# A change to a kernel

A Trainium2 kernel in raw Bass. Each change is traced through the code before it is run; then its result is given, and at the end why.

## The inputs

From the reference program:

~~~python
kernel_name = 'mk_lm_tower_d1_tok_ids256_r4_29c906'
~~~

The reference program's inputs, by name, type and shape:

~~~text
x: int32 [8, 512]
L0_tok_token_emb: float32 [8000, 64]
L0_tok_instr_emb: float32 [1024, 64]
L0_tok_arg_emb: float32 [1024, 64]
L0_tok_gamma: float32 [64]
L0_tok_beta: float32 [64]
L0_attn_Wcq: float32 [64, 96]
L0_attn_q_norm_w: float32 [96]
L0_attn_Wq_nope: float32 [96, 512]
L0_attn_Wq_rope: float32 [96, 1024]
L0_attn_Wckv: float32 [64, 32]
L0_attn_kv_norm_w: float32 [32]
L0_attn_Wk_nope: float32 [32, 512]
L0_attn_Wv: float32 [32, 512]
L0_attn_Wk_rope: float32 [64, 64]
L0_attn_W_imp: float32 [64, 1]
L0_attn_Wsel_k: float32 [64, 1536]
L0_attn_Wsel_v: float32 [64, 512]
L0_attn_Wwin_k: float32 [64, 1536]
L0_attn_Wwin_v: float32 [64, 512]
L0_attn_Wgate: float32 [64, 3]
L0_attn_Wproj: float32 [512, 64]
L0_ffn_router_w: float32 [8, 64]
L0_ffn_w1: float32 [8, 64, 64]
L0_ffn_b1: float32 [8, 64]
L0_ffn_w2: float32 [8, 64, 64]
L0_ffn_b2: float32 [8, 64]
~~~

## The kernel

This version passes the check below. Parts that the changes do not touch are left out, as marked.

~~~python
import concourse.bass as bass
from concourse import mybir
from contextlib import ExitStack
B, T, C = 8, 512, 64
P = 128
NT = T // P
TILES = B * NT
NH, NOPE, ROPE, VD = 16, 32, 64, 32
HD = NOPE + ROPE
CQ, CKV = 96, 32
KEEP = 128
QW = NOPE + ROPE + NOPE
LAT = CQ + CKV + ROPE
LATP = LAT + NOPE
NE = 8
NEXT_ID = 5
NEG = -3.0e38
PSCALE = 2.0 ** 15
K_ID, K_MASK, K_COS, K_SIN, K_IOTA, K_TRI, K_END = 0, 128, 384, 704, 1024, 1152, 1216
ARGS = ["x", "L0_tok_token_emb", "L0_tok_instr_emb", "L0_tok_arg_emb", "L0_tok_gamma", "L0_tok_beta",
        "L0_attn_Wcq", "L0_attn_q_norm_w", "L0_attn_Wq_nope", "L0_attn_Wq_rope", "L0_attn_Wckv",
        "L0_attn_kv_norm_w", "L0_attn_Wk_nope", "L0_attn_Wv", "L0_attn_Wk_rope", "L0_attn_W_imp",
        "L0_attn_Wsel_k", "L0_attn_Wsel_v", "L0_attn_Wwin_k", "L0_attn_Wwin_v", "L0_attn_Wgate",
        "L0_attn_Wproj", "L0_ffn_router_w", "L0_ffn_w1", "L0_ffn_b1", "L0_ffn_w2", "L0_ffn_b2"]
def tower(nc, d, out):
    fp32, bf16, fp16, i32 = mybir.dt.float32, mybir.dt.bfloat16, mybir.dt.float16, mybir.dt.int32
    ALU, ACT, AX = mybir.AluOpType, mybir.ActivationFunctionType, mybir.AxisListType
    ds = bass.ds
    ctx = ExitStack()
    with ctx:
        def sb(name, shape, dt=fp32):
            return ctx.enter_context(nc.sbuf_tensor(name, shape, dt))
        def ps(name, shape):
            return ctx.enter_context(nc.psum_tensor(name, shape, fp32))
        def sem(name):
            return ctx.enter_context(nc.semaphore(name))
        cst = sb("cst", [P, K_END])
        ident = cst[:, K_ID:K_ID + P]
# ... lines 39 to 52 left out
        o_b = sb("o_b", [P, NT, NH * VD])
# ... lines 54 to 61 left out
        wvs = sb("wvs", [C, NH * VD])
        wproj = sb("wproj", [P, 4, C])
        rwT = sb("rwT", [C, NE])
        w1 = sb("w1", [C, NE, C])
        w2 = sb("w2", [P, NE // 2, C])
        b1 = sb("b1", [P, NE // 2])
        b2 = sb("b2", [NE, C])
        pairsel = sb("pairsel", [NE, NE // 2, P])
        h_all = sb("h_all", [P, TILES * C])
        xn_all = sb("xn_all", [P, TILES * C])
        xnT_all = sb("xnT_all", [C, B * T])
        lat_all = sb("lat_all", [P, TILES, LATP])
        gl_all = sb("gl_all", [P, TILES, 3])
        gate_all = sb("gate_all", [P, B, 3])
        rankT = sb("rankT", [P, B, NT])
        cT_all = lat_all[0:NE].rearrange("p n c -> p (n c)")[:, 0:B * T]
        big = sb("big", [P, 3, TILES * C])
        cur = big[:, 0, :]
        scr = big[:, 1:3, :].rearrange("p a n -> p (a n)")
        st = sb("st", [P, 6, 2 * TILES])
        vall = sb("vall", [P, 9, NH * VD])
        oT = sb("oT", [P, 4, T])
# ... lines 84 to 89 left out
        lat_b = sb("lat_b", [P, NT, LATP])
# ... lines 91 to 101 left out
        NPR, NRT, NOB = 7 * P, 2 * 5 * ROPE, NT * 3 * VD
# ... lines 103 to 113 left out
        negm = [sb(f"negm{i}", [P, 3]) for i in range(2)]
        sums = [sb(f"sums{i}", [P, NT, 3]) for i in range(2)]
        rinv = sb("rinv", [P, NT, 3])
        coef = sb("coef", [P, NT, 3])
        osum = sb("osum", [P, NT, VD])
        hT = [vall[:, i, :] for i in range(4)]
        hs = [vall[:, 4 + i, :] for i in range(4)]
        cTb = vall[0:NE, 8, :]
        y1 = o_b[:, 0, 0:NT * C]
        y2 = [o_b[:, 1 + i, 0:NT * C] for i in range(2)]
        S = [ps(f"S{i}", [P, 1024]) for i in range(2)]
        PT = ps("PT", [P, 1024])
        O = ps("O", [P, 512])
        X = ps("X", [P, 512])
        s = {n: sem(n) for n in [
            "ld_x", "ld_cst", "ld_w", "ld_wimp", "ld_emb", "gathered", "kconst",
# ... lines 130 to 134 left out
            "ld_lat", "ld_xnT", "onehot_ready", "k1_moved",
            "v_psum", "v_act", "v_dve", "split_step", "v_split",
            "scores_ready", "max_ready", "probs_ready", "pT_psum", "pT_hi", "pT_sb", "pv_done", "comb_done",
            "coef_chain", "osum_part", "osum_done",
            "x_ready", "x_evac", "rope_tmp", "rope_q", "rope_k",
            "oT_psum", "oT_act", "oT_dve", "attn_psum", "h_done",
            "t2_psum", "t2_sb", "rl_psum", "rexp_in", "rexp_out", "comb_ready", "cT_psum", "cT_sb",
            "ffn_h", "ffn_gelu", "ffn_cb", "ffn_hs", "ffn_cTb", "ffn_y", "ffn_out1", "ffn_out", "stored"]}
        block = ctx.enter_context(nc.Block())
        class Chain:
            def __init__(self, eng, name):
                self.eng, self.sem, self.n = eng, s[name], 0
            def link(self, ins):
                ins.then_inc(self.sem, 1)
                self.n += 1
                self.eng.wait_ge(self.sem, self.n)
        VBANK = [S[0][:, 0:512], S[0][:, 512:1024], S[1][:, 0:512], S[1][:, 512:1024]]
        TBANK = [X[0:C, :], S[0][0:C, 0:512]]
        LEAD = ["cq", "k1", "sel", "qp0", "kp0", "qp1", "kp1", "qT0", "kT0", "sT0", "qT1"]
        NX = (NH - 2) * 5 + 2 + len(LEAD)
        def x_index(p, kind):
            return 5 * p + ["sT", "kT", "qp", "kp", "qT"].index(kind)
        def x_lead(kind):
            return LEAD.index(kind) - len(LEAD)
        def xbase(b):
            return b * NX + len(LEAD)
        def kblocks(t):
            return (t + 1) * P, KEEP, (P if t == 0 else 2 * P)
        @block.sync
        def _(sp):
            def ld(dst, src, name):
                sp.dma_start(dst, src).then_inc(s[name], 16)
            ld(xi[:], d["x"], "ld_x")
            ld(pos[:], d["c_pos"], "ld_x")
            ld(cst[:], d["c_cst"], "ld_cst")
            w = "ld_w"
            ld(wqn_raw[:], d["L0_attn_Wq_nope"], w)
            ld(wkn[:], d["L0_attn_Wk_nope"], w)
            ld(qw_col[:], d["L0_attn_q_norm_w"].rearrange("(p o) -> p o", o=1), w)
            ld(kvw_col[:], d["L0_attn_kv_norm_w"].rearrange("(p o) -> p o", o=1), w)
            ld(gamma_b[:], d["L0_tok_gamma"].partition_broadcast(P), w)
            ld(beta_b[:], d["L0_tok_beta"].partition_broadcast(P), w)
            ld(wlat[:, 0:CQ], d["L0_attn_Wcq"], w)
            ld(wlat[:, CQ:CQ + CKV], d["L0_attn_Wckv"], w)
            ld(wlat[:, CQ + CKV:LAT], d["L0_attn_Wk_rope"], w)
            ld(wlat[:, LAT:LAT + 3], d["L0_attn_Wgate"], w)
            ld(wq[:, :, NOPE:HD], d["L0_attn_Wq_rope"].rearrange("c (h r) -> c h r", h=NH), w)
            ld(wq[:, :, HD:QW], d["L0_attn_Wq_nope"].rearrange("c (h r) -> c h r", h=NH), w)
            ld(wv[:], d["L0_attn_Wv"], w)
            for dst, name in ((wkw, "L0_attn_Wwin_k"), (wks, "L0_attn_Wsel_k")):
                src = d[name].rearrange("c (h r) -> c h r", h=NH)
                ld(dst[:, :, 0:ROPE], src[:, :, NOPE:HD], w)
                ld(dst[:, :, ROPE:HD], src[:, :, 0:NOPE], w)
            ld(wvw[:], d["L0_attn_Wwin_v"], w)
            ld(wvs[:], d["L0_attn_Wsel_v"], w)
            ld(wproj[:], d["L0_attn_Wproj"].rearrange("(c p) n -> p c n", p=P), w)
            ld(rwT[:], d["c_rwT"], w)
            ld(w1[:], d["L0_ffn_w1"].rearrange("e i o -> i e o"), w)
            ld(w2[:], d["L0_ffn_w2"].rearrange("(c e) i o -> (e i) c o", e=2), w)
            ld(b1[:], d["c_b1T"], w)
            ld(b2[:], d["L0_ffn_b2"], w)
            ld(pairsel[:], d["c_pair"].rearrange("e (c m) -> e c m", c=NE // 2), w)
            sp.wait_ge(s["kconst"], 3)
            ld(wimp[:, B - 1:B], d["L0_attn_W_imp"], "ld_wimp")
            sp.wait_ge(s["phaseA"], 1)
            sp.wait_ge(s["xnT_sb"], B)
            def load_latents(b):
                sp.dma_start(lat_b[:], lat_all[:, ds(b * NT, NT), :]).then_inc(s["ld_lat"], 16)
                sp.dma_start(xn_b[:], xn_all[:, ds(b * NT * C, NT * C)].rearrange("p (t c) -> p t c", t=NT)).then_inc(s["ld_lat"], 16)
                sp.dma_start(rank_b[:], rankT[:, ds(b, 1), :].rearrange("p a t -> p (a t)")).then_inc(s["ld_lat"], 16)
            def load_rows(b):
                sp.dma_start(xnT_b[:], xnT_all[:, ds(b * T, T)]).then_inc(s["ld_xnT"], 16)
            load_latents(0)
            load_rows(0)
            with sp.Fori(0, B - 1) as b:
                sp.wait_ge(s["x_ready"], xbase(b) + x_lead("sel") + 1)
                load_latents(b + 1)
                sp.wait_ge(s["x_ready"], xbase(b) + x_index(NH - 3, "kp") + 1)
                load_rows(b + 1)
            out_v = out.rearrange("b (t p) c -> b p t c", p=P)
            with sp.Fori(0, B) as b:
                sp.wait_ge(s["ffn_out"], b + 1)
                sp.dma_start(out_v[ds(b, 1)].rearrange("a p t c -> (a p) t c"),
                             h_all[:, ds(b * NT * C, NT * C)].rearrange("p (t c) -> p t c", t=NT)).then_inc(s["stored"], 16)
            sp.wait_ge(s["stored"], 16 * B)
        @block.gpsimd
        def _(g):
# ... lines 222 to 225 left out
            for i in range(2):
                g.memset(kk[i][:, :, 0:NOPE], 0.0).then_inc(s["kconst"], 1)
            g.memset(lat_all[:, :, LAT:LATP], 0.0).then_inc(s["kconst"], 1)
            g.sem_inc(s["osum_done"], 2)
            g.wait_ge(s["idx_ready"], 1)
# ... lines 231 to 239 left out
            def rope(src, tmp, done, tiles, base_tmp):
                v = src[:, 0:tiles, NOPE:HD]
                g.tensor_tensor(tmp[:, 0, 0:tiles, :], v, cos5[:, 0:tiles, :], ALU.mult)
                g.tensor_tensor(tmp[:, 1, 0:tiles, :], v, sin5[:, 0:tiles, :], ALU.mult).then_inc(s["rope_tmp"], 1)
                g.wait_ge(s["rope_tmp"], base_tmp)
                hf = ROPE // 2
                g.tensor_tensor(src[:, 0:tiles, NOPE:NOPE + hf], tmp[:, 0, 0:tiles, 0:hf], tmp[:, 1, 0:tiles, hf:ROPE], ALU.subtract)
                g.tensor_tensor(src[:, 0:tiles, NOPE + hf:HD], tmp[:, 0, 0:tiles, hf:ROPE], tmp[:, 1, 0:tiles, 0:hf], ALU.add).then_inc(done, 1)
            def rope_q(par, b, hh, x):
                g.wait_ge(s["x_evac"], x + 2)
                rope(qs[par], rt[0], s["rope_q"], NT, b * (2 * NH) + hh * 2 + 1)
            def rope_k(par, b, hh, x):
                g.wait_ge(s["x_evac"], x + 2)
                rope(kk[par], rt[1], s["rope_k"], 5, b * (2 * NH) + hh * 2 + 2)
            def branch_sum(par, b, hh):
                g.wait_ge(s["comb_done"], b * NH + hh + 2)
                g.wait_ge(s["osum_done"], b * NH + hh + 2)
                g.tensor_tensor(osum[:], obr[par][:, :, 0, :], obr[par][:, :, 1, :], ALU.add).then_inc(s["osum_part"], 1)
                g.wait_ge(s["osum_part"], b * NH + hh + 1)
                g.tensor_tensor(o_b[:, :, ds(hh * VD, VD)], osum[:], obr[par][:, :, 2, :], ALU.add).then_inc(s["osum_done"], 1)
            def split_values(par, b, hh):
                H3 = (b * NH + hh) * 3
                V = vall[:, :, ds(hh * VD, VD)]
                g.tensor_copy(vh[par][:, 0], V).then_inc(s["split_step"], 1)
                g.wait_ge(s["split_step"], H3 + 1)
                g.nop(nofuse=True)
                g.tensor_tensor(v_rest[:], V, vh[par][:, 0], ALU.subtract).then_inc(s["split_step"], 1)
                g.wait_ge(s["split_step"], H3 + 2)
                g.nop(nofuse=True)
                g.tensor_copy(vh[par][:, 1], v_rest[:]).then_inc(s["split_step"], 1)
                g.wait_ge(s["split_step"], H3 + 3)
                g.tensor_tensor(vh[par][:, 2], v_rest[:], vh[par][:, 1], ALU.subtract).then_inc(s["v_split"], 1)
            def split_first(b):
                g.wait_ge(s["v_act"], b * 5 + 5)
                g.wait_ge(s["v_dve"], b * 4 + 4)
                g.nop(nofuse=True)
                split_values(0, b, 0)
# ... lines 277 to 281 left out
            def heads(b):
                with g.Fori(0, NH // 2 - 1) as hp:
                    for par in range(2):
                        split_values(1 - par, b, hp * 2 + (par + 1))
                        rope_q(par, b, hp * 2 + (par + 2), xbase(b) + hp * 10 + x_index(par, "qp"))
                        rope_k(par, b, hp * 2 + (par + 2), xbase(b) + hp * 10 + x_index(par, "kp"))
                        branch_sum(par, b, hp * 2 + par)
# ... lines 289 to 296 left out
                rope_k(1, b + 1, 1, xbase(b + 1) + x_lead("kp1"))
                split_first(b + 1)
            heads(B - 1)
            split_values(1, B - 1, NH - 1)
            branch_sum(0, B - 1, NH - 2)
            branch_sum(1, B - 1, NH - 1)
        @block.scalar
        def _(act):
            def copy(dst, src):
                return nc.scalar.activation(dst, src, ACT.Copy)
            act.sem_inc(s["x_evac"], 1)
            act.sem_inc(s["probs_ready"], 2)
            for k in range(2):
                act.wait_ge(s["var_ready"], k + 1)
                nc.scalar.activation(st[:, 1, 0:TILES], st[:, 0, 0:TILES], ACT.Sqrt).then_inc(s["std_ready"], 1)
            for b in range(B):
                act.wait_ge(s["xnT_psum"], b + 1)
                copy(xnT_all[:, b * T:(b + 1) * T], TBANK[b % 2]).then_inc(s["xnT_sb"], 1)
            act.wait_ge(s["var_ready"], 3)
            nc.scalar.activation(st[:, 1, :], st[:, 0, :], ACT.Sqrt).then_inc(s["std_ready"], 1)
            act.wait_ge(s["gexp_in"], 1)
            nc.scalar.activation(gate_all[:], gate_all[:], ACT.Exp).then_inc(s["gexp_out"], 1)
            def evac(dst, src, x):
                act.wait_ge(s["x_ready"], x + 1)
                copy(dst, src).then_inc(s["x_evac"], 1)
            def evac_q(par, x):
                evac(qs[par][:], X[:, 0:512].rearrange("p (t q) -> p t q", t=NT), x)
            def evac_k(par, x):
                evac(kk[par][:, :, NOPE:P], X[:, 0:5 * HD].rearrange("p (t q) -> p t q", t=5), x)
            def probs(u, t, b, U):
                n1, n2, n3 = kblocks(t)
                par, hp2 = u % 2, (u // 4) % 2
                act.wait_ge(s["max_ready"], U + 1)
                act.wait_ge(s["pT_psum"], U + 1)
                for k, (lo, n) in enumerate(((0, n1), (4 * P, n2), (5 * P, n3))):
                    last = nc.scalar.activation(pr[par][:, lo:lo + n], S[par][:, lo:lo + n], ACT.Exp,
                                                bias=negm[par][:, k:k + 1], accum_out=sums[hp2][:, t, k:k + 1])
                last.then_inc(s["probs_ready"], 1)
            def take_hi(u, t, U):
                par = u % 2
                n1, n2, n3 = kblocks(t)
                act.wait_ge(s["pT_psum"], U + 3)
                act.wait_ge(s["pv_done"], U + 1)
                for lo, n in ((0, n1), (4 * P, P + n3)):
                    nc.scalar.activation(pT[par][:, 0, lo:lo + n], PT[:, lo:lo + n], ACT.Copy, scale=PSCALE).then_inc(s["pT_hi"], 1)
            def turn(b, U, xb, p, last, nxt=None):
                for t in range(NT):
                    u = p * NT + t
# ... lines 345 to 374 left out
            def behind(b, nxt, U, first):
                def value(i):
                    act.wait_ge(s["v_psum"], b * 9 + i + 1)
                    copy(vall[:, i, :], VBANK[i % 4]).then_inc(s["v_act"], 1)
                def attended(c):
                    act.wait_ge(s["oT_psum"], (b - 1) * 4 + c + 1)
                    copy(oT[:, c, :], PT[:, 0:512]).then_inc(s["oT_act"], 1)
                value(0)
                evac(qT[0][:], X[:, 0:T], nxt + LEAD.index("qT0"))
# ... lines 384 to 401 left out
            def heads(b):
                with act.Fori(0, NH // 2 - 1) as hp:
                    for p in range(2):
                        turn(b, b * (NH * NT) + hp * 8 + p * NT, xbase(b) + hp * 10 + p * 5, p, 0)
            def last_heads(b, nxt):
                for p in range(2):
                    turn(b, b * (NH * NT) + (NH - 2 + p) * NT, xbase(b) + (NH - 2 + p) * 5, p, 1 + p, nxt)
# ... lines 409 to 415 left out
            for c in range(0, 4, 2):
                act.wait_ge(s["oT_psum"], (B - 1) * 4 + c + 1)
                copy(oT[:, c, :], PT[:, 0:512]).then_inc(s["oT_act"], 1)
            act.wait_ge(s["var_ready"], 4)
            nc.scalar.activation(st[:, 1, 0:TILES], st[:, 0, 0:TILES], ACT.Sqrt).then_inc(s["std_ready"], 1)
            for b in range(B):
                act.wait_ge(s["t2_psum"], b + 1)
                copy(xnT_all[:, b * T:(b + 1) * T], TBANK[b % 2]).then_inc(s["t2_sb"], 1)
            act.wait_ge(s["rexp_in"], 1)
            nc.scalar.activation(scr[:, 0:TILES * NE], scr[:, 0:TILES * NE], ACT.Exp).then_inc(s["rexp_out"], 1)
            for b in range(B):
                act.wait_ge(s["cT_psum"], b + 1)
                copy(cT_all[:, b * T:(b + 1) * T], [S[0], S[1]][b % 2][0:NE, 0:512]).then_inc(s["cT_sb"], 1)
            def experts(b, first):
                for c in range(4):
                    act.wait_ge(s["ffn_h"], b * 4 + c + 1)
                    act.wait_ge(s["ffn_hs"], b * 4 + c + 1)
                    nc.scalar.activation(hT[c], S[c // 2][:, (c % 2) * 512:(c % 2) * 512 + 512], ACT.Gelu,
                                         bias=b1[:, c:c + 1]).then_inc(s["ffn_gelu"], 1)
                if not first:
                    act.wait_ge(s["ffn_y"], b)
                copy(cTb, cT_all[:, ds(b * T, T)]).then_inc(s["ffn_cTb"], 1)
            experts(0, True)
            with act.Fori(0, B - 1) as b:
                experts(b + 1, False)
        @block.vector
        def _(dve):
            v = nc.vector
            ch = Chain(dve, "dve_chain")
            L = ch.link
            dve.sem_inc(s["comb_done"], 1)
            dve.sem_inc(s["pT_sb"], 1)
            dve.sem_inc(s["ffn_hs"], 4)
# ... lines 449 to 455 left out
            L(v.tensor_tensor_scan(lastst[:], onesr[:], segst[:], 0.0, ALU.mult, ALU.max))
            v.tensor_tensor(argsf[:], pos[:], lastst[:], ALU.subtract).then_inc(s["pos_ready"], 1)
            dve.wait_ge(s["posT"], 1)
            v.tensor_copy(idx[:], X[:, 0:3 * NT * B].rearrange("p (a t b) -> p a t b", a=3, t=NT)).then_inc(s["idx_ready"], 1)
            dve.wait_ge(s["ld_cst"], 16)
            v.tensor_copy(identb[:], ident)
            L(v.tensor_copy(maskb[:], cst[:, K_MASK:K_MASK + 2 * P]))
            dve.wait_ge(s["ld_w"], 16 * N_W)
            sm = float(HD) ** -0.5
            L(v.tensor_scalar(qw_col[:], qw_col[:], sm, None, ALU.mult))
# ... lines 466 to 468 left out
            v.tensor_scalar(wv[:], wv[:], kvw_col[:], None, ALU.mult)
            v.tensor_scalar(wlat[:, CQ + CKV:LAT], wlat[:, CQ + CKV:LAT], 1.0 / NH, None, ALU.mult).then_inc(s["wq_scaled"], 1)
            dve.wait_ge(s["wT_psum"], 1)
            v.tensor_copy(wqnT[:], S[0][:, 0:4 * CQ].rearrange("p (c q) -> p c q", c=4))
# ... lines 473 to 478 left out
            v.tensor_copy(wq[:, :, 0:NOPE], S[1][0:CQ, 0:512].rearrange("p (h q) -> p h q", h=NH)).then_inc(s["wabs_sb"], 1)
            def bc(ap, shape):
                return ap.to_broadcast(shape)
            def rsqrt(n, k):
                a, r, y, z = (st[:, i, 0:n] for i in (0, 1, 2, 3))
                dve.wait_ge(s["std_ready"], k)
                L(v.reciprocal(y, r))
                L(v.tensor_tensor(z, y, y, ALU.mult))
                L(v.tensor_tensor(z, z, a, ALU.mult))
                L(v.tensor_scalar(z, z, -0.5, 1.5, ALU.mult, ALU.add))
                L(v.tensor_tensor(y, y, z, ALU.mult))
# ... lines 490 to 565 left out
            def maxima(u, t, U):
                par = u % 2
                n1, n2, n3 = kblocks(t)
                dve.wait_ge(s["scores_ready"], U + 1)
                v.tensor_reduce(negm[par][:, 0:1], S[par][:, 0:n1], op=ALU.max, axis=AX.X, negate=True)
                v.tensor_reduce(negm[par][:, 1:2], S[par][:, 4 * P:4 * P + n2], op=ALU.max, axis=AX.X, negate=True)
                v.tensor_reduce(negm[par][:, 2:3], S[par][:, 5 * P:5 * P + n3], op=ALU.max, axis=AX.X, negate=True).then_inc(s["max_ready"], 1)
            def take_lo(u, t, U):
                par = u % 2
                n1, n2, n3 = kblocks(t)
                for k, (lo, n) in enumerate(((0, n1), (4 * P, P + n3))):
                    dve.wait_ge(s["pT_hi"], 2 * U + k + 1)
                    last = v.scalar_tensor_tensor(pT[par][:, 1, lo:lo + n], PT[:, lo:lo + n], PSCALE, pT[par][:, 0, lo:lo + n],
                                                  ALU.mult, ALU.subtract)
                last.then_inc(s["pT_sb"], 1)
            def combine(par, b, H):
                dve.wait_ge(s["probs_ready"], H * NT + 6)
                v.reciprocal(rinv[:], sums[par][:]).then_inc(s["coef_chain"], 1)
                dve.wait_ge(s["coef_chain"], H * 2 + 1)
                v.tensor_tensor(coef[:], rinv[:], bc(gate_all[:, ds(b, 1), :], [P, NT, 3]), ALU.mult).then_inc(s["coef_chain"], 1)
                dve.wait_ge(s["coef_chain"], H * 2 + 2)
                dve.wait_ge(s["osum_done"], H + 1)
                dve.wait_ge(s["pv_done"], H * NT + 6)
                v.tensor_tensor(obr[par][:].rearrange("p t k d -> p (t k) d"),
                                O[:, 0:NT * 3 * VD].rearrange("p (a d) -> p a d", d=VD),
                                bc(coef[:].rearrange("p t k -> p (t k)").unsqueeze(2), [P, NT * 3, VD]),
                                ALU.mult).then_inc(s["comb_done"], 1)
            def turn(b, H, p, last):
                U = H * NT
                for t in range(NT):
                    u = p * NT + t
                    if last < 2 or t < 1:
                        maxima(u + 3, (t + 3) % NT, U + t + 3)
                    if last < 2 or t < 3:
                        take_lo(u + 1, (t + 1) % NT, U + t + 1)
                combine(p, b, H)
            def mark_selected(b):
                dve.wait_ge(s["ld_lat"], b * 48 + 48)
                v.tensor_tensor(onehot[:], bc(iota_row.unsqueeze(1), [P, NT, KEEP]),
                                bc(rank_b[:].unsqueeze(2), [P, NT, KEEP]), ALU.is_equal).then_inc(s["onehot_ready"], 1)
            def attended(b, c):
                dve.wait_ge(s["oT_psum"], b * 4 + c + 1)
                v.tensor_copy(oT[:, c, :], PT[:, 512:1024]).then_inc(s["oT_dve"], 1)
            def residual(b):
                dve.wait_ge(s["attn_psum"], b + 1)
                hb = h_all[:, ds(b * (NT * C), NT * C)]
                v.tensor_tensor(hb, O[:, 0:NT * C], hb, ALU.add).then_inc(s["h_done"], 1)
            def behind(b, U, first):
                dve.wait_ge(s["x_evac"], xbase(b) + x_lead("k1") + 2)
                v.tensor_copy(k1T[:], k1n[:]).then_inc(s["k1_moved"], 1)
                for i in range(1, 9, 2):
                    dve.wait_ge(s["v_psum"], b * 9 + i + 1)
                    v.tensor_copy(vall[:, i, :], VBANK[i % 4]).then_inc(s["v_dve"], 1)
                if not first:
                    attended(b - 1, 1)
# ... lines 621 to 630 left out
            def heads(b):
                with dve.Fori(0, NH // 2 - 1) as hp:
                    turn(b, b * NH + hp * 2, 0, 0)
                    turn(b, b * NH + hp * 2 + 1, 1, 0)
# ... lines 635 to 646 left out
            dve.wait_ge(s["h_done"], B)
            layernorm(xn_all[:], h_all[:], 4).then_inc(s["xn_ready"], 1)
            n = TILES * NE
            e3 = scr[:, 0:n].rearrange("p (n e) -> p n e", e=NE)
            c3 = scr[:, n:2 * n].rearrange("p (n e) -> p n e", e=NE)
            big4 = big[:, 0, :].rearrange("p (n a e) -> p n a e", n=TILES, a=NE)
            eq4 = big[:, 2, :].rearrange("p (n a e) -> p n a e", n=TILES, a=NE)
            m = st[:, 4, 0:TILES]
            r3 = st[:, 5, 0:TILES]
            dve.wait_ge(s["rl_psum"], 1)
            l3 = X[:, 0:n].rearrange("p (n e) -> p n e", e=NE)
            L(v.tensor_reduce(m, l3, op=ALU.max, axis=AX.X))
            v.tensor_tensor(e3, l3, bc(m.unsqueeze(2), [P, TILES, NE]), ALU.subtract).then_inc(s["rexp_in"], 1)
            dve.wait_ge(s["rexp_out"], 1)
            L(v.tensor_reduce(m, e3, op=ALU.add, axis=AX.X))
            L(v.reciprocal(r3, m))
            L(v.tensor_tensor(e3, e3, bc(r3.unsqueeze(2), [P, TILES, NE]), ALU.mult))
# ... lines 664 to 672 left out
            L(v.tensor_reduce(c3, big4, op=ALU.add, axis=AX.X))
            L(v.tensor_scalar(c3, c3, 2.0, None, ALU.is_lt))
            L(v.tensor_tensor(c3, c3, e3, ALU.mult))
            L(v.tensor_reduce(m, c3, op=ALU.add, axis=AX.X))
            L(v.tensor_scalar(m, m, 1e-12, None, ALU.max))
            L(v.reciprocal(r3, m))
            v.tensor_tensor(c3, c3, bc(r3.unsqueeze(2), [P, TILES, NE]), ALU.mult).then_inc(s["comb_ready"], 1)
            def expert_scale(b):
                for c in range(4):
                    dve.wait_ge(s["ffn_cb"], b * 4 + c + 1)
                    dve.wait_ge(s["ffn_gelu"], b * 4 + c + 1)
                    v.tensor_tensor(hs[c], hT[c], PT[:, (c % 2) * 512:(c % 2) * 512 + 512], ALU.mult).then_inc(s["ffn_hs"], 1)
            def finish(b):
                dve.wait_ge(s["ffn_y"], b + 1)
                v.tensor_tensor(y1, O[:, 0:NT * C], xn_all[:, ds(b * (NT * C), NT * C)], ALU.add).then_inc(s["ffn_out1"], 1)
                dve.wait_ge(s["ffn_out1"], b + 1)
                hb = h_all[:, ds(b * (NT * C), NT * C)]
                v.tensor_tensor(hb, y1, hb, ALU.add).then_inc(s["ffn_out"], 1)
            expert_scale(0)
            with dve.Fori(0, B - 1) as b:
                finish(b)
                expert_scale(b + 1)
            finish(B - 1)
        @block.tensor
        def _(pe):
            mm, tp = nc.tensor.matmul, nc.tensor.transpose
            pe.sem_inc(s["pv_done"], 2)
            pe.sem_inc(s["pT_psum"], 2)
            pe.wait_ge(s["ld_cst"], 16)
            pe.wait_ge(s["pos_ready"], 1)
            for a, src in enumerate((xf, instr, argsf)):
                for t in range(NT):
                    o = (a * NT + t) * B
# ... lines 706 to 712 left out
            last.then_inc(s["wT_psum"], 1)
            pe.wait_ge(s["wT_sb"], 1)
            for c in range(4):
                last = mm(S[1][0:CQ, c * P:(c + 1) * P], wqnT[:, c, :], wknBD[:, c, :], start=True, stop=True)
            last.then_inc(s["wabs_psum"], 1)
            pe.wait_ge(s["wabs_sb"], 1)
            def transposes(ready, name, sb_name):
                pe.wait_ge(s["xn_ready"], ready)
                for b in range(B):
                    if b >= 2:
                        pe.wait_ge(s[sb_name], b - 1)
                    for t in range(NT):
                        n_ = (b * NT + t) * C
                        last = tp(TBANK[b % 2][:, t * P:(t + 1) * P], xn_all[:, n_:n_ + C], ident)
                    last.then_inc(s[name], 1)
            pe.wait_ge(s["idx_ready"], 1)
            transposes(1, "xnT_psum", "xnT_sb")
            pe.wait_ge(s["ld_wimp"], 16)
            pe.wait_ge(s["xnT_sb"], B)
            for b in range(B):
                last = mm(O[0:B, :], wimp[:, B - 1 - b:2 * B - 1 - b], xnT_all[:, b * T:(b + 1) * T], start=(b == 0), stop=(b == B - 1))
            last.then_inc(s["imp_psum"], 1)
# ... lines 735 to 747 left out
            pe.wait_ge(s["lat_sb"], 2 * B)
            mm(O[:, 0:TILES * 3], ones[:], gl_all[:].rearrange("p n g -> p (n g)"), start=True, stop=True).then_inc(s["gsum_psum"], 1)
            pe.wait_ge(s["phaseA"], 1)
            def x_wait(x):
                pe.wait_ge(s["x_evac"], x + 1)
            def q_proj(h, x):
                x_wait(x)
                for t in range(NT):
                    last = mm(X[:, t * QW:(t + 1) * QW], cqT[:, t * P:(t + 1) * P],
                              wq[:].rearrange("c h q -> c (h q)")[:, ds(h * QW, QW)], start=True, stop=True)
                last.then_inc(s["x_ready"], 1)
            def k_proj(h, x):
                x_wait(x)
                pe.nop(nofuse=True)
                for t in range(NT):
                    mm(X[:, t * HD:(t + 1) * HD], xnT_b[:, t * P:(t + 1) * P],
                       wkw[:].rearrange("c h q -> c (h q)")[:, ds(h * HD, HD)], start=True, stop=True)
                mm(X[:, NT * HD:5 * HD], selxT[:], wks[:].rearrange("c h q -> c (h q)")[:, ds(h * HD, HD)],
                   start=True, stop=True).then_inc(s["x_ready"], 1)
            def q_turn(par, x, H):
                x_wait(x)
                pe.wait_ge(s["rope_q"], H + 1)
                for t in range(NT):
                    last = tp(X[:, t * P:(t + 1) * P], qs[par][:, t, :], ident)
                last.then_inc(s["x_ready"], 1)
            def k_turn(par, x, H):
                x_wait(x)
                pe.wait_ge(s["rope_k"], H + 1)
                for t in range(NT):
                    last = tp(X[:, t * P:(t + 1) * P], kk[par][:, t, :], ident)
                last.then_inc(s["x_ready"], 1)
            def s_turn(par, x, H):
                x_wait(x)
                pe.wait_ge(s["rope_k"], H + 1)
                tp(X[:, 0:P], kk[par][:, 4, :], ident).then_inc(s["x_ready"], 1)
# ... lines 783 to 806 left out
            def scores(u, t, par, U):
                pe.wait_ge(s["probs_ready"], U + 1)
                z = S[u % 2]
                n1, n2, n3 = kblocks(t)
                q = qT[par][:, t * P:(t + 1) * P]
                mm(z[:, 0:n1], q, k1T[:, 0:n1], start=True, stop=True)
                mm(z[:, n1 - P:n1], identb[:], maskb[:, P:2 * P], start=False, stop=True, skip_group_check=True)
                mm(z[:, 4 * P:5 * P], q, ksT[par][:], start=True, stop=True)
                mm(z[:, 5 * P:5 * P + n3], q, kwT[par][:, (t + 1) * P - n3:(t + 1) * P], start=True, stop=True)
                mm(z[:, 5 * P:5 * P + n3], identb[:], maskb[:, 2 * P - n3:2 * P], start=False, stop=True, skip_group_check=True).then_inc(s["scores_ready"], 1)
            def turn_probs(u, t, U):
                pe.wait_ge(s["probs_ready"], U + 3)
                pe.wait_ge(s["pT_sb"], U + 1)
                n1, n2, n3 = kblocks(t)
                src = pr[u % 2]
                for lo in list(range(0, n1, P)) + list(range(4 * P, 5 * P + n3, P)):
                    last = tp(PT[:, lo:lo + P], src[:, lo:lo + P], ident)
                last.then_inc(s["pT_psum"], 1)
# ... lines 825 to 839 left out
            def turn(h, H, xb, p, last, b=None, nxt=None):
                U = H * NT
# ... lines 842 to 864 left out
                def value(i):
                    if i >= 4 and i % 2 == 0:
                        pe.wait_ge(s["v_act"], b * 5 + (i - 4) // 2 + 1)
                    if i >= 4 and i % 2 == 1:
                        pe.wait_ge(s["v_dve"], b * 4 + (i - 5) // 2 + 1)
                    if i < 4:
                        lhs, rhs = k1n[0:CKV, i * P:(i + 1) * P], wv[:]
                    elif i < 8:
                        lhs, rhs = xnT_b[:, (i - 4) * P:(i - 3) * P], wvw[:]
                    else:
                        lhs, rhs = selxT[:], wvs[:]
                    mm(VBANK[i % 4], lhs, rhs, start=True, stop=True).then_inc(s["v_psum"], 1)
                def attended(c):
                    if c >= 2:
                        pe.wait_ge(s[["oT_act", "oT_dve"][c % 2]], (b - 1) * 2 + 1)
                    for t in range(NT):
                        last = tp(PT[:, (c % 2) * 512 + t * P:(c % 2) * 512 + (t + 1) * P], o_b[:, t, c * P:(c + 1) * P], ident)
                    last.then_inc(s["oT_psum"], 1)
# ... lines 883 to 913 left out
            def project(b, H):
                pe.wait_ge(s["comb_done"], H + 1)
                pe.wait_ge(s["oT_act"], b * 2 + 2)
                pe.wait_ge(s["oT_dve"], b * 2 + 2)
                for t in range(NT):
                    for c in range(4):
                        last = mm(O[:, t * C:(t + 1) * C], oT[:, c, t * P:(t + 1) * P], wproj[:, c, :], start=(c == 0), stop=(c == 3))
                last.then_inc(s["attn_psum"], 1)
            def heads(b):
                with pe.Fori(0, NH // 2 - 1) as hp:
                    for p in range(2):
                        turn(hp * 2 + p, b * NH + hp * 2 + p, xbase(b) + hp * 10 + p * 5, p, 0)
# ... lines 926 to 943 left out
                for t in range(NT):
                    last = tp(PT[:, (c % 2) * 512 + t * P:(c % 2) * 512 + (t + 1) * P], o_b[:, t, c * P:(c + 1) * P], ident)
                last.then_inc(s["oT_psum"], 1)
            project(B - 1, B * NH)
            pe.wait_ge(s["h_done"], B)
            pe.wait_ge(s["x_evac"], xbase(B) - len(LEAD) + 1)
            transposes(2, "t2_psum", "t2_sb")
            pe.wait_ge(s["t2_sb"], B)
            for n_ in range(TILES):
                last = mm(X[:, n_ * NE:(n_ + 1) * NE], xnT_all[:, n_ * P:(n_ + 1) * P], rwT[:], start=True, stop=True)
            last.then_inc(s["rl_psum"], 1)
            pe.wait_ge(s["comb_ready"], 1)
            for b in range(B):
                if b >= 2:
                    pe.wait_ge(s["cT_sb"], b - 1)
                for t in range(NT):
                    n_ = (b * NT + t) * NE + TILES * NE
                    last = tp([S[0], S[1]][b % 2][0:NE, t * P:(t + 1) * P], scr[:, n_:n_ + NE], ident)
                last.then_inc(s["cT_psum"], 1)
            pe.wait_ge(s["cT_sb"], B)
            def hidden(b):
                for c in range(4):
                    pe.wait_ge(s["ffn_hs"], b * 4 + c + 1)
                    pe.nop(nofuse=True)
                    mm(S[c // 2][:, (c % 2) * 512:(c % 2) * 512 + 512], w1[:, 2 * c:2 * c + 2, :].rearrange("i e o -> i (e o)"),
                       xnT_all[:, ds(b * T, T)], start=True, stop=True).then_inc(s["ffn_h"], 1)
            def weights(b):
                for c in range(4):
                    pe.wait_ge(s["ffn_hs"], b * 4 + c + 3)
                    pe.nop(nofuse=True)
                    mm(PT[:, (c % 2) * 512:(c % 2) * 512 + 512], pairsel[:, c, :], cT_all[:, ds(b * T, T)],
                       start=True, stop=True).then_inc(s["ffn_cb"], 1)
            def outputs(b, first):
                pe.wait_ge(s["ffn_hs"], b * 4 + 8)
                pe.wait_ge(s["ffn_cTb"], b + 1)
                if not first:
                    pe.wait_ge(s["ffn_out1"], b)
                for t in range(NT):
                    for c in range(4):
                        mm(O[:, t * C:(t + 1) * C], hs[c][:, t * P:(t + 1) * P], w2[:, c, :], start=(c == 0), stop=False)
                    last = mm(O[:, t * C:(t + 1) * C], cTb[:, t * P:(t + 1) * P], b2[:], start=False, stop=True)
                last.then_inc(s["ffn_y"], 1)
            hidden(0)
            weights(0)
            hidden(1)
            outputs(0, True)
            weights(1)
            with pe.Fori(0, B - 2) as b:
                hidden(b + 2)
                outputs(b + 1, False)
                weights(b + 2)
            outputs(B - 1, False)
N_W = 26
def _constants():
    import numpy as np
    c = np.zeros((P, K_END), np.float32)
    c[:, K_ID:K_ID + P] = np.eye(P)
    q, k = np.arange(P)[:, None], np.arange(P)[None, :]
    c[:, K_MASK:K_MASK + P] = np.where(k > q, 0.0, -1e30)
    c[:, K_MASK + P:K_MASK + 2 * P] = np.where(k <= q, 0.0, -1e30)
    f = 1.0 / 10000.0 ** (np.arange(0, ROPE, 2, dtype=np.float32) / ROPE)
    ang = np.outer(np.arange(T, dtype=np.float32), f)
    for col, tab in ((K_COS, np.cos(ang)), (K_SIN, np.sin(ang))):
        for t in range(5):
            rows = tab[(t % NT) * P:(t % NT) * P + P]
            c[:, col + t * ROPE:col + (t + 1) * ROPE] = np.concatenate([rows, rows], 1)
    c[:, K_IOTA:K_IOTA + P] = np.arange(P)
    c[:, K_TRI:K_TRI + NE * NE] = (np.arange(NE)[None, :] < np.arange(NE)[:, None]).astype(np.float32).reshape(-1)
    pos = np.tile(np.arange(T, dtype=np.float32), (B, 1))
    pair = np.zeros((NE, NE // 2, 2, P // 2), np.float32)
    for e in range(NE):
        pair[e, e // 2, e % 2] = 1.0
    return {"c_cst": c, "c_pos": pos, "c_pair": pair.reshape(NE, -1)}
def kernel(**inputs):
# ... lines 1018 to 1027 left out
    for name, a in given.items():
        arrays[f"in_{name}_dram"] = a
        aps[name] = nc.dram_tensor(f"in_{name}_dram", a.shape, _mybir.dt.from_np(a.dtype), kind="ExternalInput").ap()
    out = nc.dram_tensor("out_0_dram", (B, T, C), _mybir.dt.float32, kind="ExternalOutput").ap()
# ... lines 1032 to 1035 left out
~~~

## The check

Each version is built for the chip and then run in the instruction-level simulator with its race detector on. The run must end, and the outputs must be finite and agree with the reference within bounds. A version can fail by a data race, a semaphore race, a deadlock, NaN or inf, wrong values, a read of memory that it has not written, or a refusal by the build. The simulator fills memory that was never written with NaN and refuses most reads of bytes that still belong to an earlier tile.

## Change 1, to the kernel above

~~~diff
--- before.py
+++ after.py
@@ -65,8 +65,9 @@
         w1 = sb("w1", [C, NE, C])
         w2 = sb("w2", [P, NE // 2, C])
         b1 = sb("b1", [P, NE // 2])
-        b2 = sb("b2", [NE, C])
-        pairsel = sb("pairsel", [NE, NE // 2, P])
+        b2 = sb("b2", [3 * NE, C])
+        pairsel_in = sb("pairsel_in", [3 * NE, NE // 2, P])
+        pairsel = sb("pairsel", [3 * NE, NE // 2, P], bf16)
         h_all = sb("h_all", [P, TILES * C])
         xn_all = sb("xn_all", [P, TILES * C])
         xnT_all = sb("xnT_all", [C, B * T])
@@ -74,7 +75,7 @@
         gl_all = sb("gl_all", [P, TILES, 3])
         gate_all = sb("gate_all", [P, B, 3])
         rankT = sb("rankT", [P, B, NT])
-        cT_all = lat_all[0:NE].rearrange("p n c -> p (n c)")[:, 0:B * T]
+        cT_all = lat_all[0:3 * NE].rearrange("p n c -> p (n c)")[:, 0:B * T // 2].bitcast(bf16)
         big = sb("big", [P, 3, TILES * C])
         cur = big[:, 0, :]
         scr = big[:, 1:3, :].rearrange("p a n -> p (a n)")
@@ -117,10 +118,11 @@
         coef = sb("coef", [P, NT, 3])
         osum = sb("osum", [P, NT, VD])
         hT = [vall[:, i, :] for i in range(4)]
-        hs = [vall[:, 4 + i, :] for i in range(4)]
-        cTb = vall[0:NE, 8, :]
-        y1 = o_b[:, 0, 0:NT * C]
-        y2 = [o_b[:, 1 + i, 0:NT * C] for i in range(2)]
+        hs = [[vall[:, 4 + i, :] for i in range(4)], [big[:, 0, i * 512:(i + 1) * 512] for i in range(4)]]
+        cTb = [vall[0:3 * NE, 8, :], big[0:3 * NE, 1, 0:T]]
+        cparts = lat_b[:].rearrange("p t c -> p (t c)")[:, 0:TILES * 3 * NE].rearrange("p (n a e) -> p n a e", n=TILES, a=3)
+        cpart_b = lat_all[:].rearrange("p n c -> p (n c)")[:, B * T // 2:B * T // 2 + TILES * NE // 2].bitcast(bf16).rearrange("p (n e) -> p n e", e=NE)
+        y1 = [o_b[:, i, 0:NT * C] for i in range(2)]
         S = [ps(f"S{i}", [P, 1024]) for i in range(2)]
         PT = ps("PT", [P, 1024])
         O = ps("O", [P, 512])
@@ -138,7 +140,7 @@
             "coef_chain", "osum_part", "osum_done",
             "x_ready", "x_evac", "rope_tmp", "rope_q", "rope_k",
             "oT_psum", "oT_act", "oT_dve", "attn_psum", "h_done",
-            "t2_psum", "t2_sb", "rl_psum", "rexp_in", "rexp_out", "comb_ready", "cT_psum", "cT_sb",
+            "t2_psum", "t2_sb", "rl_psum", "rexp_in", "rexp_out", "comb_ready", "pairsel_ready", "cT_psum", "cT_sb",
             "ffn_h", "ffn_gelu", "ffn_cb", "ffn_hs", "ffn_cTb", "ffn_y", "ffn_out1", "ffn_out", "stored"]}
         block = ctx.enter_context(nc.Block())
         class Chain:
@@ -192,8 +194,9 @@
             ld(w1[:], d["L0_ffn_w1"].rearrange("e i o -> i e o"), w)
             ld(w2[:], d["L0_ffn_w2"].rearrange("(c e) i o -> (e i) c o", e=2), w)
             ld(b1[:], d["c_b1T"], w)
-            ld(b2[:], d["L0_ffn_b2"], w)
-            ld(pairsel[:], d["c_pair"].rearrange("e (c m) -> e c m", c=NE // 2), w)
+            for i in range(3):
+                ld(b2[i * NE:(i + 1) * NE, :], d["L0_ffn_b2"], w)
+                ld(pairsel_in[i * NE:(i + 1) * NE], d["c_pair"].rearrange("e (c m) -> e c m", c=NE // 2), w)
             sp.wait_ge(s["kconst"], 3)
             ld(wimp[:, B - 1:B], d["L0_attn_W_imp"], "ld_wimp")
             sp.wait_ge(s["phaseA"], 1)
@@ -300,6 +303,14 @@
             split_values(1, B - 1, NH - 1)
             branch_sum(0, B - 1, NH - 2)
             branch_sum(1, B - 1, NH - 1)
+            g.wait_ge(s["cT_sb"], B)
+            for k in range(2):
+                g.tensor_copy(cTb[k], cT_all[:, k * T:(k + 1) * T]).then_inc(s["ffn_cTb"], 1)
+            with g.Fori(0, B // 2 - 1) as i:
+                for k in range(2):
+                    g.wait_ge(s["ffn_y"], i * 2 + (k + 1))
+                    g.nop(nofuse=True)
+                    g.tensor_copy(cTb[k], cT_all[:, ds(i * (2 * T) + (k + 2) * T, T)]).then_inc(s["ffn_cTb"], 1)
         @block.scalar
         def _(act):
             def copy(dst, src):
@@ -425,19 +436,13 @@
             nc.scalar.activation(scr[:, 0:TILES * NE], scr[:, 0:TILES * NE], ACT.Exp).then_inc(s["rexp_out"], 1)
             for b in range(B):
                 act.wait_ge(s["cT_psum"], b + 1)
-                copy(cT_all[:, b * T:(b + 1) * T], [S[0], S[1]][b % 2][0:NE, 0:512]).then_inc(s["cT_sb"], 1)
-            def experts(b, first):
+                copy(cT_all[:, b * T:(b + 1) * T], PT[0:3 * NE, (b % 2) * 512:(b % 2) * 512 + 512]).then_inc(s["cT_sb"], 1)
+            with act.Fori(0, B) as b:
                 for c in range(4):
                     act.wait_ge(s["ffn_h"], b * 4 + c + 1)
                     act.wait_ge(s["ffn_hs"], b * 4 + c + 1)
                     nc.scalar.activation(hT[c], S[c // 2][:, (c % 2) * 512:(c % 2) * 512 + 512], ACT.Gelu,
                                          bias=b1[:, c:c + 1]).then_inc(s["ffn_gelu"], 1)
-                if not first:
-                    act.wait_ge(s["ffn_y"], b)
-                copy(cTb, cT_all[:, ds(b * T, T)]).then_inc(s["ffn_cTb"], 1)
-            experts(0, True)
-            with act.Fori(0, B - 1) as b:
-                experts(b + 1, False)
         @block.vector
         def _(dve):
             v = nc.vector
@@ -653,8 +658,8 @@
             eq4 = big[:, 2, :].rearrange("p (n a e) -> p n a e", n=TILES, a=NE)
             m = st[:, 4, 0:TILES]
             r3 = st[:, 5, 0:TILES]
-            dve.wait_ge(s["rl_psum"], 1)
-            l3 = X[:, 0:n].rearrange("p (n e) -> p n e", e=NE)
+            dve.wait_ge(s["rl_psum"], B)
+            l3 = PT[:, 0:n].rearrange("p (n e) -> p n e", e=NE)
             L(v.tensor_reduce(m, l3, op=ALU.max, axis=AX.X))
             v.tensor_tensor(e3, l3, bc(m.unsqueeze(2), [P, TILES, NE]), ALU.subtract).then_inc(s["rexp_in"], 1)
             dve.wait_ge(s["rexp_out"], 1)
@@ -676,23 +681,34 @@
             L(v.tensor_reduce(m, c3, op=ALU.add, axis=AX.X))
             L(v.tensor_scalar(m, m, 1e-12, None, ALU.max))
             L(v.reciprocal(r3, m))
-            v.tensor_tensor(c3, c3, bc(r3.unsqueeze(2), [P, TILES, NE]), ALU.mult).then_inc(s["comb_ready"], 1)
-            def expert_scale(b):
+            L(v.tensor_tensor(c3, c3, bc(r3.unsqueeze(2), [P, TILES, NE]), ALU.mult))
+            for i in range(2):
+                L(v.tensor_copy(cpart_b, c3))
+                L(v.tensor_copy(cparts[:, :, i, :], cpart_b))
+                last = v.tensor_tensor(c3 if i == 0 else cparts[:, :, 2, :], c3, cparts[:, :, i, :], ALU.subtract)
+                if i == 0:
+                    L(last)
+            last.then_inc(s["comb_ready"], 1)
+            v.tensor_copy(pairsel[:], pairsel_in[:]).then_inc(s["pairsel_ready"], 1)
+            def expert_scale(b, par):
                 for c in range(4):
                     dve.wait_ge(s["ffn_cb"], b * 4 + c + 1)
                     dve.wait_ge(s["ffn_gelu"], b * 4 + c + 1)
-                    v.tensor_tensor(hs[c], hT[c], PT[:, (c % 2) * 512:(c % 2) * 512 + 512], ALU.mult).then_inc(s["ffn_hs"], 1)
-            def finish(b):
+                    v.tensor_tensor(hs[par][c], hT[c], PT[:, (c % 2) * 512:(c % 2) * 512 + 512], ALU.mult).then_inc(s["ffn_hs"], 1)
+            def finish(b, y):
                 dve.wait_ge(s["ffn_y"], b + 1)
-                v.tensor_tensor(y1, O[:, 0:NT * C], xn_all[:, ds(b * (NT * C), NT * C)], ALU.add).then_inc(s["ffn_out1"], 1)
+                v.tensor_tensor(y, O[:, 0:NT * C], xn_all[:, ds(b * (NT * C), NT * C)], ALU.add).then_inc(s["ffn_out1"], 1)
                 dve.wait_ge(s["ffn_out1"], b + 1)
                 hb = h_all[:, ds(b * (NT * C), NT * C)]
-                v.tensor_tensor(hb, y1, hb, ALU.add).then_inc(s["ffn_out"], 1)
-            expert_scale(0)
-            with dve.Fori(0, B - 1) as b:
-                finish(b)
-                expert_scale(b + 1)
-            finish(B - 1)
+                v.tensor_tensor(hb, y, hb, ALU.add).then_inc(s["ffn_out"], 1)
+            expert_scale(0, 0)
+            expert_scale(1, 1)
+            with dve.Fori(0, (B - 2) // 2) as i:
+                for k in range(2):
+                    finish(i * 2 + k, y1[k])
+                    expert_scale(i * 2 + (k + 2), k)
+            finish(B - 2, y1[0])
+            finish(B - 1, y1[1])
         @block.tensor
         def _(pe):
             mm, tp = nc.tensor.matmul, nc.tensor.transpose
@@ -716,7 +732,7 @@
                 last = mm(S[1][0:CQ, c * P:(c + 1) * P], wqnT[:, c, :], wknBD[:, c, :], start=True, stop=True)
             last.then_inc(s["wabs_psum"], 1)
             pe.wait_ge(s["wabs_sb"], 1)
-            def transposes(ready, name, sb_name):
+            def transposes(ready, name, sb_name, behind_evac=None):
                 pe.wait_ge(s["xn_ready"], ready)
                 for b in range(B):
                     if b >= 2:
@@ -725,6 +741,9 @@
                         n_ = (b * NT + t) * C
                         last = tp(TBANK[b % 2][:, t * P:(t + 1) * P], xn_all[:, n_:n_ + C], ident)
                     last.then_inc(s[name], 1)
+                    if behind_evac is not None and b >= 1:
+                        pe.wait_ge(s[sb_name], b)
+                        behind_evac(b - 1)
             pe.wait_ge(s["idx_ready"], 1)
             transposes(1, "xnT_psum", "xnT_sb")
             pe.wait_ge(s["ld_wimp"], 16)
@@ -947,53 +966,60 @@
             project(B - 1, B * NH)
             pe.wait_ge(s["h_done"], B)
             pe.wait_ge(s["x_evac"], xbase(B) - len(LEAD) + 1)
-            transposes(2, "t2_psum", "t2_sb")
+            def router(b):
+                for n_ in range(b * NT, b * NT + NT):
+                    last = mm(PT[:, n_ * NE:(n_ + 1) * NE], xnT_all[:, n_ * P:(n_ + 1) * P], rwT[:], start=True, stop=True)
+                last.then_inc(s["rl_psum"], 1)
+            transposes(2, "t2_psum", "t2_sb", router)
             pe.wait_ge(s["t2_sb"], B)
-            for n_ in range(TILES):
-                last = mm(X[:, n_ * NE:(n_ + 1) * NE], xnT_all[:, n_ * P:(n_ + 1) * P], rwT[:], start=True, stop=True)
-            last.then_inc(s["rl_psum"], 1)
+            router(B - 1)
+            def hidden(b, waits=True):
+                for c in range(4):
+                    if waits:
+                        pe.wait_ge(s["ffn_gelu"], b * 4 + (c - 3))
+                        pe.nop(nofuse=True)
+                    mm(S[c // 2][:, (c % 2) * 512:(c % 2) * 512 + 512], w1[:, 2 * c:2 * c + 2, :].rearrange("i e o -> i (e o)"),
+                       xnT_all[:, ds(b * T, T)], start=True, stop=True).then_inc(s["ffn_h"], 1)
+            def weights(b, c):
+                pe.wait_ge(s["ffn_hs"], b * 4 + c + 3)
+                pe.nop(nofuse=True)
+                mm(PT[:, (c % 2) * 512:(c % 2) * 512 + 512], pairsel[:, c, :], cT_all[:, ds(b * T, T)],
+                   start=True, stop=True).then_inc(s["ffn_cb"], 1)
+            def outputs(b, par, first, more=True):
+                pe.wait_ge(s["ffn_hs"], b * 4 + 8)
+                pe.wait_ge(s["ffn_cTb"], b + 1)
+                if not first:
+                    pe.wait_ge(s["ffn_out1"], b)
+                for t in range(NT):
+                    for c in range(4):
+                        mm(O[:, t * C:(t + 1) * C], hs[par][c][:, t * P:(t + 1) * P], w2[:, c, :], start=(c == 0), stop=False)
+                    last = mm(O[:, t * C:(t + 1) * C], cTb[par][:, t * P:(t + 1) * P], b2[:], start=False, stop=True)
+                    if t < NT - 1 and more:
+                        weights(b + 1, t)
+                last.then_inc(s["ffn_y"], 1)
+                if more:
+                    weights(b + 1, NT - 1)
+            hidden(0, False)
             pe.wait_ge(s["comb_ready"], 1)
             for b in range(B):
                 if b >= 2:
                     pe.wait_ge(s["cT_sb"], b - 1)
                 for t in range(NT):
-                    n_ = (b * NT + t) * NE + TILES * NE
-                    last = tp([S[0], S[1]][b % 2][0:NE, t * P:(t + 1) * P], scr[:, n_:n_ + NE], ident)
+                    last = tp(PT[0:3 * NE, (b % 2) * 512 + t * P:(b % 2) * 512 + (t + 1) * P],
+                              cparts[:, b * NT + t].rearrange("p a e -> p (a e)"), ident)
                 last.then_inc(s["cT_psum"], 1)
             pe.wait_ge(s["cT_sb"], B)
-            def hidden(b):
-                for c in range(4):
-                    pe.wait_ge(s["ffn_hs"], b * 4 + c + 1)
-                    pe.nop(nofuse=True)
-                    mm(S[c // 2][:, (c % 2) * 512:(c % 2) * 512 + 512], w1[:, 2 * c:2 * c + 2, :].rearrange("i e o -> i (e o)"),
-                       xnT_all[:, ds(b * T, T)], start=True, stop=True).then_inc(s["ffn_h"], 1)
-            def weights(b):
-                for c in range(4):
-                    pe.wait_ge(s["ffn_hs"], b * 4 + c + 3)
-                    pe.nop(nofuse=True)
-                    mm(PT[:, (c % 2) * 512:(c % 2) * 512 + 512], pairsel[:, c, :], cT_all[:, ds(b * T, T)],
-                       start=True, stop=True).then_inc(s["ffn_cb"], 1)
-            def outputs(b, first):
-                pe.wait_ge(s["ffn_hs"], b * 4 + 8)
-                pe.wait_ge(s["ffn_cTb"], b + 1)
-                if not first:
-                    pe.wait_ge(s["ffn_out1"], b)
-                for t in range(NT):
-                    for c in range(4):
-                        mm(O[:, t * C:(t + 1) * C], hs[c][:, t * P:(t + 1) * P], w2[:, c, :], start=(c == 0), stop=False)
-                    last = mm(O[:, t * C:(t + 1) * C], cTb[:, t * P:(t + 1) * P], b2[:], start=False, stop=True)
-                last.then_inc(s["ffn_y"], 1)
-            hidden(0)
-            weights(0)
+            pe.wait_ge(s["pairsel_ready"], 1)
+            for c in range(4):
+                weights(0, c)
             hidden(1)
-            outputs(0, True)
-            weights(1)
-            with pe.Fori(0, B - 2) as b:
-                hidden(b + 2)
-                outputs(b + 1, False)
-                weights(b + 2)
-            outputs(B - 1, False)
-N_W = 26
+            outputs(0, 0, True)
+            with pe.Fori(0, (B - 2) // 2) as i:
+                for k in range(2):
+                    hidden(i * 2 + (k + 2))
+                    outputs(i * 2 + (k + 1), 1 - k, False)
+            outputs(B - 1, 1, False, False)
+N_W = 30
 def _constants():
     import numpy as np
     c = np.zeros((P, K_END), np.float32)
~~~

### Trace

1. The hunks in order.
 - Buffers: `b2` becomes [24, C]; `pairsel_in` is fp32 [24, 4, 128]; `pairsel` becomes bf16.
 - Aliases: `cT_all` is a bf16 view of `lat_all[0:24]`; `hs` and `cTb` become pairs using `big`; `cparts` lies on `lat_b`; `cpart_b` on `lat_all`; `y1` is a pair on `o_b`.
 - Semaphores: `pairsel_ready` is new.
 - SP: three loads each of `b2` and `pairsel_in`; `N_W` goes to 30.
 - GpSimd takes over the `cTb` copies, counted by `ffn_cTb`.
 - ACT: the cT source moves to `PT`; the gelu loop runs B trips.
 - DVE: logits come from `PT`; a three-way split is added; `finish` and `expert_scale` take a parity.
 - PE: `router` sits inside `transposes`; `hidden` waits on `ffn_gelu`; `weights` is interleaved into `outputs`.

2. Load count. The printed `ld_w` loads before were 6 (wqn_raw to beta) + 4 (wlat) + 2 (wq) + 1 (wv) + 4 (wkw, wks) + wvw, wvs, wproj, rwT, w1, w2, b1, b2, pairsel = 26. Two become six, so 30 equals `N_W = 30`. DVE waits for 480 before it goes on, and `pairsel_in` is read by DVE far later.

3. Space. `b2` keeps 256 bytes per partition, `pairsel_in` keeps the old 2048, and the bf16 `pairsel` adds 1024. The total cannot be formed because declarations are left out; growth is 1 KiB.

4. Alias extents. LATP = 96+32+64+32 = 224. `lat_b` has 4*224 = 896 columns and `cparts` takes 32*24 = 768. `lat_all` has 7168 columns; `cT_all` takes words 0 to 2047, giving 4096 bf16 = B*T; `cpart_b` takes words 2048 to 2175, giving 256 bf16 = 32*8. The two do not meet.

5. Are the old contents of `lat_all` and `lat_b` finished with? `load_latents(7)` reads one and writes the other, and DVE itself waited in `mark_selected` for `b * 48 + 48`, 384 at the last batch. PE readers of `lat_b` precede `h_done` at B, which DVE waits for. Lead code is partly left out; the printed chain orders the reuse.

6. Router in PT. `PT` was last read by the `oT` copies, and `project` waits `oT_act` and `oT_dve` at `b * 2 + 2`. Trip b=1 of `transposes` waits `t2_sb >= 1`, then `router(0)` reads columns 0 to 511 of `xnT_all`; a middle trip b=4 waits 4 and runs router(3). The last, `router(7)`, follows `t2_sb >= 8`. Each writes 32 columns, 256 in all, in one bank. DVE reads only after `rl_psum >= B`, with 8 increments made. Could DVE read the bank during PE writes? The wait for 8 rules it out.

7. `hidden(0, False)` has no waits. It writes all four S banks. S[0]'s first half was TBANK[1], drained by `t2_sb >= B`; attention readers are behind `h_done`. cT no longer uses S, so the missing wait hides nothing.

8. The split. c3 is chained with `L`; `cpart_b` rounds it, `cparts[:, :, 0, :]` takes it back to fp32, c3 becomes the remainder through `L(last)`. At i=1 the same is done and part 2 is the rest. Every read after a write has a chain wait. The last op carries `comb_ready`. Three parts of 8 significant bits cover a 24-bit fp32, so the bf16 cast in the ACT copy should lose next to nothing, and pairsel is 0/1, so the broadcast stays accurate.

9. Transposes of cparts. Input [128, 24] with contiguous (a e), fp32 with fp32 `ident`, output PT[0:24] in halves. PE follows `comb_ready`, which follows DVE's reading of the logits. At b=2 PE waits `cT_sb >= 1`, at b=7 it waits 6; each half is free by then. `weights(0, 0)` comes after `cT_sb >= B` and `pairsel_ready`. Both operands of that matmul are bf16 and it writes fp32 PSUM.

10. `cTb[1]` lies on `big[0:24, 1, 0:512]`, which is exactly e3 and c3. Does GpSimd overwrite c3 early? It waits `cT_sb >= 8`, reached only past `comb_ready`, which the final c3 read posts. `cTb[0]` lies on vall row 8, last read by GpSimd's own value splits. GpSimd touches only SBUF here. `hs[1]` covers big4, whose reduce was chained on the same DVE.

11. Is refill of `cTb` safe? Trip i=0, k=0 waits `ffn_y >= 1` and copies batch 2 into `cTb[0]`, read by outputs(0). The last, i=2, k=1, waits 6 and copies batch 7 into `cTb[1]`, read by outputs(5). Increments total 2+6 = 8; outputs(7) waits 8. The first two copies post back to back and outputs(0) waits for 1. The Trainium skill puts GpSimd's queue among the strict FIFO ones but says consecutive Pool instructions are no barrier between cores. Both instructions use partitions 0 to 23, so cores 0 and 1 do them in the same order. A small doubt stays about how the completion is modelled.

12. PE and DVE counts. `ffn_hs` starts at 4. `weights(0,2)` needs 5, posted by expert_scale(0) c=0, whose PT half it reuses. PE then runs hidden(1), with gelu waits 1 to 4, then outputs(0) at hs 8. Inside, weights(1,0) needs 7, weights(1,1) needs 8, weights(1,2) needs 9. The 9th comes from expert_scale(1, 1) c=0, which DVE runs before finish(0) and which needs cb 5 and gelu 5, both issued already. weights(1,3) needs 10 likewise. No cycle appears here.

13. Loop trip i=0, k=0: hidden(2) waits gelu 5 to 8; gelu(1, c) needs hs 5+c, already met. outputs(1, par 1) waits hs 12, cTb 2 and out1 1; finish(0) gives the last after `ffn_y` 1. weights(2,2) waits 13, from expert_scale(2,0) which follows finish(0) on DVE and needs weights(2,0). Middle, i=1, k=1: hidden(5), outputs(4, 0), hs 24. Final loop trip i=2, k=1: hidden(7), outputs(6, 0) with weights(7, t). outputs(7, 1) has `more` False and waits hs 36 = 4+32. Cycle closed off to the end.

14. Double buffers. expert_scale(2, 0) overwrites hs[0] after finish(0) saw `ffn_y` 1, so outputs(0) has read it. O is rewritten only after `ffn_out1`. Gelu overwrites hT[c] after hs b*4+c+1, the scale of batch b-1. S banks are rewritten after their own gelu count, one bank per c, so PE and ACT stay in different banks. PT halves alternate likewise. The interleaved weights matmuls fall after `stop=True` of a group and in another bank, so O's accumulation is not broken.

15. `y1`: finish(6) and finish(7) run back to back, with different slots; reuse of a slot is two batches apart and behind its own op's later waits. The bias matmul contracts 24 rows of `cTb` with three copies of `b2`, giving the full sum. The store waits on `ffn_out`, whose count stays B.

16. No fault survives. The riskiest new access is the write of `cTb[1]` over c3, closed by `g.wait_ge(s["cT_sb"], B)`. Remaining doubts are the unprinted space total and acceptance of the bitcast views. The forecast is that the version passes.

Verdict before the run: it passes the check (chance of passing: 83 in 100).

### Result

The version passed the check.

## Why change 1 passed

A near version failed with a data race:

~~~text
RaceCondition: Single-core race (core 0)
WRITE(vall) without proper synchronization with prior op READ(vall) which is PE instruction #21642, but this WRITE is only synchronized with PE instructions through #21637.
Prior Instruction I-5195 :  PE Matmult out=[dt.float32@O_set+128:[[512, 128], [1, 64]]] in=[dt.float32@b2_set:[[64, 24], [1, 64]], dt.float32@vall_set+4352:[[4608, 24], [1, 128]]] start_tensor_calc=False stop_tensor_calc=True tile_size=(32, 128) tile_position=(0, 0) 
Current Instruction I-929 :  PL TensorCopy out=[dt.float32@vall_set+4096:[[4608, 24], [1, 512]]] in=[dt.bfloat16@lat_all_set:R[Pool_tmp_934][[14336, 24], [1, 512]]]  update:S[ffn_cTb]++1
~~~

From that version to this one (the hunks that bear on the fault; 2 others are left out):

~~~diff
--- before.py
+++ after.py
@@ -306,9 +305,11 @@
             branch_sum(1, B - 1, NH - 1)
             g.wait_ge(s["cT_sb"], B)
-            with g.Fori(0, B // 2) as i:
+            for k in range(2):
+                g.tensor_copy(cTb[k], cT_all[:, k * T:(k + 1) * T]).then_inc(s["ffn_cTb"], 1)
+            with g.Fori(0, B // 2 - 1) as i:
                 for k in range(2):
-                    g.wait_ge(s["cTb_used"], i * 2 + k + 1)
+                    g.wait_ge(s["ffn_y"], i * 2 + (k + 1))
                     g.nop(nofuse=True)
-                    g.tensor_copy(cTb[k], cT_all[:, ds(i * (2 * T) + k * T, T)]).then_inc(s["ffn_cTb"], 1)
+                    g.tensor_copy(cTb[k], cT_all[:, ds(i * (2 * T) + (k + 2) * T, T)]).then_inc(s["ffn_cTb"], 1)
         @block.scalar
         def _(act):
@@ -695,22 +696,21 @@
                     dve.wait_ge(s["ffn_gelu"], b * 4 + c + 1)
                     v.tensor_tensor(hs[par][c], hT[c], PT[:, (c % 2) * 512:(c % 2) * 512 + 512], ALU.mult).then_inc(s["ffn_hs"], 1)
-            def finish(b):
+            def finish(b, y):
                 dve.wait_ge(s["ffn_y"], b + 1)
-                v.tensor_tensor(y1, O[:, 0:NT * C], xn_all[:, ds(b * (NT * C), NT * C)], ALU.add).then_inc(s["ffn_out1"], 1)
+                v.tensor_tensor(y, O[:, 0:NT * C], xn_all[:, ds(b * (NT * C), NT * C)], ALU.add).then_inc(s["ffn_out1"], 1)
                 dve.wait_ge(s["ffn_out1"], b + 1)
                 hb = h_all[:, ds(b * (NT * C), NT * C)]
-                v.tensor_tensor(hb, y1, hb, ALU.add).then_inc(s["ffn_out"], 1)
+                v.tensor_tensor(hb, y, hb, ALU.add).then_inc(s["ffn_out"], 1)
             expert_scale(0, 0)
             expert_scale(1, 1)
             with dve.Fori(0, (B - 2) // 2) as i:
                 for k in range(2):
-                    finish(i * 2 + k)
+                    finish(i * 2 + k, y1[k])
                     expert_scale(i * 2 + (k + 2), k)
-            finish(B - 2)
-            finish(B - 1)
+            finish(B - 2, y1[0])
+            finish(B - 1, y1[1])
         @block.tensor
         def _(pe):
             mm, tp = nc.tensor.matmul, nc.tensor.transpose
-            pe.sem_inc(s["cTb_used"], 2)
             pe.sem_inc(s["pv_done"], 2)
             pe.sem_inc(s["pT_psum"], 2)
@@ -1000,5 +1000,4 @@
                 if more:
                     weights(b + 1, NT - 1)
-                pe.sem_inc(s["cTb_used"], 1)
             hidden(0, False)
             pe.wait_ge(s["comb_ready"], 1)
~~~

The fragile place is the refill of `cTb[0]` and `cTb[1]` on GpSimd while PE may still be reading the same slot in `outputs`. The line that holds it is `g.wait_ge(s["ffn_y"], i * 2 + (k + 1))`. `ffn_y` rides on `last.then_inc(s["ffn_y"], 1)`, the last bias matmul of a batch. The Trainium skill's PSUM page says that an increment attached to an engine instruction fires on its completion, and its TensorE page says that matmuls complete in program order. So a count of b+1 covers every read of that slot by `outputs(b)`.

The near version waited on `cTb_used`, seeded with 2 and raised by a bare `pe.sem_inc(s["cTb_used"], 1)` after the batch. By the same PSUM page, a semaphore op on the sequencer waits only for dispatch. The message fits. The write starts at `vall_set+4096`, which is 8*512, so it is `cTb[0]`. The read at `vall_set+4352` is 256 columns further, and the output `O_set+128` is 2*64, so it is the bias matmul of t = 2. It is PE #21642, while the TensorCopy is ordered only through #21637. The batch index is not printed. This sort of early increment is a hazard on a chip too (not run).

The trace in hindsight. The forecast was right. Step 11 decided it: "Trip i=0, k=0 waits `ffn_y >= 1` and copies batch 2 into `cTb[0]`, read by outputs(0)", with a last wait of 6 and 8 increments in all, which recount correctly. It left unsaid that `ffn_y` rides on a matmul, which is the very thing the near version's `cTb_used` lacked. Step 16 ranked the write of `cTb[1]` over c3 as riskier.



Steps 3 and 5 rested partly on left-out declarations and lead code. The result settles the space total, the bitcast views and, for the simulator only, the two back-to-back Pool copies that step 11 left in doubt.

To carry over. When a change moves a buffer refill to another engine, check that the semaphore it waits on proves the last reading matmul complete, as an increment on that matmul itself or on a later matmul does and a bare `sem_inc` after it, with no wait for the matmul and no drain between, does not, and that the count names the batch that last read that slot.
